# A change to a kernel

A Trainium2 kernel in raw Bass. Each change is traced through the code before it is run; then its result is given, and at the end why.

## The inputs

From the reference program:

~~~python
kernel_name = 'mk_conv_attn_hybrid_d2_conv_nchw256_r4_436eb7'
~~~

The reference program's inputs, by name, type and shape:

~~~text
x: float32 [16, 64, 16, 16]
L0_conv_W1: float32 [64, 64]
L0_conv_b1: float32 [64]
L0_conv_Wl: float32 [9, 256, 128]
L0_conv_bl: float32 [9, 128]
L0_conv_Wr: float32 [9, 256, 128]
L0_conv_Wf: float32 [128, 256]
L0_conv_bf: float32 [256]
L0_conv_W2: float32 [64, 64]
L0_conv_b2: float32 [64]
L1_attn_W_in: float32 [64, 256]
L1_attn_b_in: float32 [256]
L1_attn_W_conv: float32 [128, 128]
L1_attn_b_conv: float32 [128]
L1_attn_A_log: float32 [128, 16]
L1_attn_W_bc: float32 [128, 32]
L1_attn_b_bc: float32 [32]
L1_attn_W_dt: float32 [128, 128]
L1_attn_b_dt: float32 [128]
L1_attn_W_out: float32 [128, 64]
L1_attn_b_out: float32 [64]
L1_ffn_Wr: float32 [64, 8]
L1_ffn_br: float32 [8]
L1_ffn_ln_g: float32 [8, 64]
L1_ffn_ln_b: float32 [8, 64]
L1_ffn_W1: float32 [8, 64, 256]
L1_ffn_b1: float32 [8, 256]
L1_ffn_W2: float32 [8, 256, 64]
L1_ffn_b2: float32 [8, 64]
~~~

## The kernel

This version passes the check below. Parts that the changes do not touch are left out, as marked.

~~~python
import concourse.bass as bass
from concourse import mybir
from contextlib import ExitStack
B, D, HW = 16, 64, 256
HALF = B // 2
G = HALF
T = 2 * HW
HID, NODES, NE = 128, 64, 9
NODE = {"A": (0, 32), "B": (32, 48), "C": (48, 64)}
EDGES = [("A", "B"), ("B", "A"), ("A", "C"), ("C", "A"), ("B", "C"), ("C", "B"), ("A", "A"), ("B", "B"), ("C", "C")]
INNER, ST = 128, 16
BLK = INNER // ST
NBLK = INNER // BLK
SLOTS = NBLK // 2
CHUNKS = 4
# ... lines 16 to 21 stand in the diff
for _name, _n in (("b1", EXP * KC), ("bl", NE), ("b_in", 2), ("b_conv", 1), ("b_dt", 1),
                  ("b_out", 1), ("b2", EXP), ("cb2", 1), ("ln_g", EXP), ("ln_b", EXP)):
    R[_name] = _at
# ... lines 25 to 31 stand in the diff
prep1 cols_ev wmt_ev a_exp a_neg a_selx prep2 wz bz b1c wbr ffn_g ffn_h ffn_l
cen1 sq1 var1 ln1 rs1 xn1 z_mm g_mm xc sg
dtz_mm b_mm c_rep_mm sp_abs sp_exp sp_ln sp_relu cs dt u dt_out u_out dt_in0 dt_in1 dhi dlo dt_pe u_in0 u_in1 u_in2 u_in3 col0 aexp
bm scan cm ysum
yg po t1 cen2 sq2 var2 ln2 rs2 lnq rq tn xn2 xh2 xl2
lg lgb m1 dd ex s1 ms1 o1 e2 m2 s2 s2r ms2 o2 den rden num wt wn wtr wtc wt_out wb0 wb1 wb2
f1 gl f2 me acc out_sem""".split()
def rep(ap, axis, n):
    v = ap.unsqueeze(axis)
    return v.broadcast_to([*v.shape[:axis], n, *v.shape[axis + 1:]])
def build(nc, x, cW1, cb1, Wl, bl, Wr, Wf, bf, cW2, cb2, W_in, b_in, W_conv, b_conv, A_log, W_bc, b_bc,
          W_dt, b_dt, W_out, b_out, fWr, fbr, ln_g, ln_b, W1, b1, W2, b2, out):
# ... lines 44 to 46 left out
    AX = mybir.AxisListType.X
    dt_dram = nc.dram_tensor("dt_scratch", (2, BLK, NBLK, T), fp32, kind="Internal").ap()
    u_dram = nc.dram_tensor("u_scratch", (2, BLK, NBLK, T), fp32, kind="Internal").ap()
    w_dram = nc.dram_tensor("w_scratch", (2, 2 * EXP, HW), fp32, kind="Internal").ap()
    ctx = ExitStack()
    with ctx:
        def sb(name, shape, dt=fp32):
            return ctx.enter_context(nc.sbuf_tensor(name, shape, dt))
        S = {n: ctx.enter_context(nc.semaphore(n)) for n in SEMS}
        def since(eng, name, count):
            if count <= 0:
                return
            eng.wait_ge(S[name], count)
        def so_far(g, ahead):
            return min(g + ahead, G)
# ... lines 62 to 72 left out
        ident = sb("ident", [128, 128])
# ... lines 74 to 76 left out
        gsel = sb("gsel", [128, NBLK])
# ... lines 78 to 85 left out
        cols = sb("cols", [128, NROWS])
# ... lines 87 to 95 left out
        Aneg = sb("Aneg", [128, NBLK])
        Aexp = sb("Aexp", [128, NBLK])
# ... lines 98 to 105 left out
        W2s = sb("W2s", [128, EXP, KC, D])
        b1c = sb("b1c", [128, EXP * KC])
# ... lines 108 to 117 left out
        av = sb("av", [128, NBLK, T])
        ub = sb("ub", [128, NBLK, T])
        RING = 8
        hs = sb("hs", [128, RING, 2, T])
        ygs = sb("ygs", [128, T])
        t1 = sb("t1s", [128, 2, HW])
        sq2 = sb("sq2s", [128, HW])
        rs2 = sb("rs2s", [128, HW])
        rqs = sb("rqs", [128, HW])
# ... lines 127 to 132 stand in the diff
        wbs = sb("wbs", [128, EXP, HW])
        hb = sb("hb", [128, 4, T])
        mes = sb("mes", [128, 4, HW])
        acc = sb("accs", [128, 2, HW])
        def within(buf, at, shape):
            n = 1
            for d in shape:
                n *= d
            names = "abcd"[:len(shape)]
            view = buf[:, at:at + n]
            if len(shape) > 1:
                view = view.rearrange("p (" + " ".join(names) + ") -> p " + " ".join(names), **dict(zip(names[1:], shape[1:])))
            return view, at + n
        gn = hs[:, :, :, :].rearrange("p a b t -> p (a b t)")[:, 0:HALF * HW].rearrange("p (b f) -> p b f", b=HALF)
        buf0 = av[:, :, :].rearrange("p m t -> p (m t)")
        buf1 = ub[:, :, :].rearrange("p m t -> p (m t)")
        sel0 = hs[:, RING - 1, :, :].rearrange("p a t -> p (a t)")[:, 0:4 * 128].rearrange("p (m n) -> p m n", m=4)
        B0 = hs[:, RING - 2, 0, :]
        W1g = wbs[:, :, :]
        W1r = hb[:, :, :].rearrange("p r t -> p (r t)").rearrange("p (e f) -> p e f", e=EXP)
        Wrs_raw, at = within(buf0, 0, [NE, 2, HID])
        Wls, at = within(buf0, at, [NE, 2, HID])
# ... lines 155 to 160 stand in the diff
        Asel, at = within(buf1, at, [ST, BLK])
        cb1s, at = within(buf1, at, [NODES])
        cW1bd, at = within(buf1, at, [2 * NODES])
        rows, at = within(buf1[0:NROWS], at, [128])
        assert at <= NBLK * T
        P = ctx.enter_context(nc.psum_tensor("P", [128, 8, 512], fp32))
        BB = 2
        XD, XA, XB, XC, YS = 3, 4, 5, 6, 7
        v = nc.vector
        a_ = nc.scalar
        pe = nc.tensor
        gp = nc.gpsimd
        chances = P[:, XC, 64:64 + 4 * EXP].rearrange("p (c e) -> p c e", e=EXP)
        def gbank(g):
            return XC if g < 2 else XB
# ... lines 176 to 201 left out
                    sp_.wait_ge(S["dt_out"], 16 * (g + 1))
                if 4 * c not in BY_PE:
                    sp_.dma_start(av[:, 4 * c:4 * c + 4, :], rep(dt_dram[p][:, 4 * c:4 * c + 4, :], 0, ST)).then_inc(S[f"dt_in{c}"], 16)
                if c == (g == 0):
                    sp_.wait_ge(S["u_out"], 16 * (g + 1))
                sp_.dma_start(ub[:, 4 * c:4 * c + 4, :], rep(u_dram[p][:, 4 * c:4 * c + 4, :], 0, ST)).then_inc(S[f"u_in{c}"], 16)
        def sp_weights(sp_, g):
# ... lines 209 to 215 stand in the diff
                                  rep(w_dram[g % 2][EXP * h + lo:EXP * h + hi, :], 0, 64)).then_inc(S[f"wb{r}"], 16)
        def sp_out(sp_, g, p):
            sp_.wait_ge(S["acc"], EXP * (g + 1))
            for h in range(2):
                sp_.dma_start(ov[h, :, g:g + 1, :], acc[64 * h:64 * h + 64, p:p + 1, :]).then_inc(S["out_sem"], 16)
        @block.sync
        def _(sp_):
# ... lines 223 to 236 left out
            def row(name, ap, off=0):
                sp_.dma_start(rows[R[name] + off:R[name] + off + ap.shape[0], 0:ap.shape[-1]], ap).then_inc(S["ld_rows"], 16)
            row("b1", b1.rearrange("e (k f) -> (e k) f", f=128))
            row("bl", bl)
            sp_.dma_start(rows[R["b_in"]:R["b_in"] + 1, :], b_in[0:INNER].unsqueeze(0)).then_inc(S["ld_rows"], 16)
            sp_.dma_start(rows[R["b_in"] + 1:R["b_in"] + 2, :].rearrange("p (q c e) -> p q c e", q=4, c=4),
                          b_in[INNER:2 * INNER].rearrange("(c q e) -> q c e", c=4, q=4).unsqueeze(0)).then_inc(S["ld_rows"], 16)
            row("b_conv", b_conv.unsqueeze(0))
            row("b_dt", b_dt.unsqueeze(0))
            sp_.dma_start(bbc[:, :], b_bc.rearrange("(a s) -> a s", a=2)).then_inc(S["ld_rows"], 16)
            for h in range(2):
# ... lines 248 to 253 stand in the diff
            for h in range(2):
                sp_.dma_start(W1r[64 * h:64 * h + 64, :, :], W1.rearrange("e d n -> d e n")).then_inc(S["ld_ffn"], 16)
            sp_.dma_start(W2s[:, :, :, :], W2.rearrange("e (k p) d -> p e k d", p=128)).then_inc(S["ld_dup"], 16)
            for h in range(2):
                sp_.dma_start(Wrt[64 * h:64 * h + 64, h, :], fWr).then_inc(S["ld_dup"], 16)
            sp_.dma_start(brs[:, :], rep(fbr, 0, 128)).then_inc(S["ld_dup"], 16)
            for g in range(2):
# ... lines 261 to 269 left out
        def step_input(eng, by, g, p):
# ... lines 271 to 274 left out
            by.tensor_tensor(dts[:, p, :], rl[:, :], sp[:, :], ALU.add).then_inc(S["dt"], 1)
            eng.wait_ge(S["dt"], g + 1)
            by.tensor_tensor(u[:, :], dts[:, p, :], xc[:, p, :], ALU.mult).then_inc(S["u"], 1)
        def pool_restart(eng, g, c):
            if 4 * c not in BY_PE:
                since(eng, f"dt_in{c}", loads(c, g))
            gp.memset(av[:, 4 * c:4 * c + 4, :].rearrange("p m (h f) -> p m h f", h=2)[:, :, :, 0:1], 0.0).then_inc(S["col0"], 1)
        def pool_slot(eng, g, p, n):
            eng.wait_ge(S["scan"], SLOTS * g + n + 1)
            if n == 0:
                eng.wait_ge(S["cs"], g + 1)
            at = (SLOTS * g + n) % RING
# ... lines 287 to 293 stand in the diff
            else:
                eng.wait_ge(S["acc"], EXP * g + e)
                prev = acc[:, p, :]
            gp.tensor_tensor(acc[:, p, :], prev, mes[:, e % 4, :], ALU.add).then_inc(S["acc"], 1)
        def pool_dlo(eng, g):
            eng.wait_ge(S["dhi"], g + 1)
            gp.tensor_tensor(D2[0:64, :], dts[64:128, g % 2, :], D2[64:128, :], ALU.subtract).then_inc(S["dlo"], 1)
        def pool_x2(eng, g):
# ... lines 302 to 304 left out
            since(eng, "acc", EXP * g)
            gp.tensor_tensor(X2[64:128, :], xnt2[:, :], X2[0:64, :], ALU.subtract).then_inc(S["xl2"], 1)
        def pool_router(eng, g):
            eng.wait_ge(S["xl2"], g + 1)
            eng.wait_ge(S["o2"], g + 1)
            gp.tensor_tensor(rt[:, 9], rt[:, 8], rep(rv[:, 2], 2, EXP), ALU.mult).then_inc(S["num"], 1)
            eng.wait_ge(S["num"], g + 1)
            gp.tensor_tensor(rt[:, 10], rt[:, 9], rt[:, 4], ALU.add).then_inc(S["wt"], 1)
            eng.wait_ge(S["wt"], g + 1)
            eng.wait_ge(S["rden"], g + 1)
            since(eng, "wtr", 2 * g)
            gp.tensor_tensor(rt[:, 11], rt[:, 10], rep(rv[:, 5], 2, EXP), ALU.mult).then_inc(S["wn"], 1)
        @block.gpsimd
        def _(eng):
            gp.memset(cW1bd[:, :], 0.0).then_inc(S["k_cw1"], 1)
            gp.memset(ident[:, :], 0.0).then_inc(S["k_zero"], 1)
            gp.memset(avg_m[:, :], 0.0).then_inc(S["k_zero"], 1)
            gp.memset(cW2bd[:, :], 0.0).then_inc(S["k_zero"], 1)
            gp.memset(Wrt[:, :, :], 0.0).then_inc(S["k_zero"], 1)
# ... lines 324 to 329 stand in the diff
            for h in range(2):
                gp.memset(avg_m[64 * h:64 * h + 64, 64 * h:64 * h + 64], 1.0 / D).then_inc(S["k_misc"], 1)
            eng.wait_ge(S["k_misc"], 2)
            gp.affine_select(out=ident[:, :], in_=ident[:, :], compare_op=ALU.not_equal, fill=1.0, base=0,
                             pattern=[[-1, 128]], channel_multiplier=1).then_inc(S["k_ident"], 1)
            pv = pair_m[:, :].rearrange("p (a b) -> p a b", b=2)
            gp.affine_select(out=pv, in_=pv, compare_op=ALU.is_ge, fill=0.0, base=0,
                             pattern=[[-2, 64], [0, 2]], channel_multiplier=1).then_inc(S["k_sel"], 1)
            gp.affine_select(out=gsel[:, :], in_=gsel[:, :], compare_op=ALU.is_ge, fill=0.0, base=0,
                             pattern=[[-BLK, NBLK]], channel_multiplier=1).then_inc(S["k_sel"], 1)
            eng.wait_ge(S["k_sel"], 2)
            gp.affine_select(out=pv, in_=pv, compare_op=ALU.is_ge, fill=0.0, base=1,
                             pattern=[[2, 64], [0, 2]], channel_multiplier=-1).then_inc(S["k_sel"], 1)
            gp.affine_select(out=gsel[:, :], in_=gsel[:, :], compare_op=ALU.is_ge, fill=0.0, base=BLK - 1,
                             pattern=[[BLK, NBLK]], channel_multiplier=-1).then_inc(S["k_sel"], 1)
            gp.memset(epst[:, :], EPS).then_inc(S["k_misc"], 1)
            gp.memset(eps2t[:, :], EPS * EPS).then_inc(S["k_misc"], 1)
            gp.memset(onet[:, :], 1.0).then_inc(S["k_misc"], 1)
            for e in range(EXP):
                gp.memset(rank[:, :, e:e + 1], float(EXP - e)).then_inc(S["k_misc"], 1)
            eng.wait_ge(S["k_ident"], 1)
            gp.tensor_tensor(cen_m[:, :], ident[:, :], avg_m[:, :], ALU.subtract).then_inc(S["k_misc"], 1)
            for k, m in enumerate(BY_PE):
                gp.tensor_tensor(selD[:, k, :].rearrange("p (s e) -> p s e", e=BLK), rep(ident[:, BLK * k:BLK * k + BLK], 1, ST),
                                 rep(ident[:, BLK * m:BLK * m + BLK], 1, ST), ALU.add).then_inc(S["k_seld"], 1)
            for m in range(4):
                gp.tensor_copy(sel0[:, m, :].rearrange("p (s e) -> p s e", e=BLK),
                               rep(ident[:, BLK * m:BLK * m + BLK], 1, ST)).then_inc(S["k_sel0"], 1)
            eng.wait_ge(S["ld_wr"], 32)
            for ti, t in enumerate("ABC"):
                e0, e1, e2 = node_edges(t)
                gp.tensor_tensor(Wrsum[:, ti], Wrs_raw[:, e0], Wrs_raw[:, e1], ALU.add).then_inc(S["wrs_ready"], 1)
            eng.wait_ge(S["wrs_ready"], 3)
            for ti, t in enumerate("ABC"):
                gp.tensor_tensor(Wrsum[:, ti], Wrsum[:, ti], Wrs_raw[:, node_edges(t)[2]], ALU.add).then_inc(S["wrs_ready"], 1)
            eng.wait_ge(S["ld_ffn"], 32)
            eng.wait_ge(S["cols_ev"], 1)
            gp.tensor_tensor(W1g[:, :, :], W1r[:, :, :], rep(cols[:, R["ln_g"]:R["ln_g"] + EXP], 2, FH),
                             ALU.mult).then_inc(S["ffn_g"], 1)
            eng.wait_ge(S["ffn_h"], 1)
            gp.tensor_tensor(W1L[:, :, :], W1g[:, :, :], W1H[:, :, :], ALU.subtract).then_inc(S["ffn_l"], 1)
# ... lines 371 to 376 left out
            def body(i, p, nxt, nxt2, prev):
                q = 1 - p
                def weighted(lo):
                    if prev is not None:
                        for e in range(lo, lo + 2):
# ... lines 382 to 387 left out
                if nxt is not None:
                    step_input(eng, gp, nxt, q)
# ... lines 390 to 399 left out
                if nxt is not None:
                    eng.wait_ge(S["cm"], SLOTS * i + 6)
                    if prev is not None:
                        eng.wait_ge(S["acc"], EXP * prev + 4)
# ... lines 404 to 421 left out
        def act_lnA1(eng, g, bank=XD):
            eng.wait_ge(S["cen1"], g + 1)
            since(eng, "var1", g)
            a_.activation(sq[:, :], P[:, bank, 0:HW], ACT.Square).then_inc(S["sq1"], 1)
        def act_lnA2(eng, g, bank=XD):
            eng.wait_ge(S["var1"], g + 1)
            since(eng, "xn1", g)
            a_.activation(rs[:, :], P[:, bank, HW:T], ACT.Ln, bias=epst[:, 0:1]).then_inc(S["ln1"], 1)
            eng.wait_ge(S["ln1"], g + 1)
            a_.activation(rs[:, :], rs[:, :], ACT.Exp, scale=-0.5).then_inc(S["rs1"], 1)
        def act_siluz(eng, g):
# ... lines 433 to 436 left out
            a_.activation(xc[:, g % 2, :], P[:, XA, :], ACT.Silu, bias=bz[:, 0:1]).then_inc(S["xc"], 1)
        def act_silug(eng, g):
            eng.wait_ge(S["g_mm"], g + 1)
            since(eng, "yg", g - 2)
            a_.activation(sg[:, g % 3, :], P[:, gbank(g), :], ACT.Silu, bias=cols[:, R["b_in"] + 1:R["b_in"] + 2]).then_inc(S["sg"], 1)
        def act_abs(eng, g):
            eng.wait_ge(S["dtz_mm"], g + 1)
            since(eng, "dt", g)
            a_.activation(sp[:, :], P[:, XA, :], ACT.Abs, bias=cols[:, R["b_dt"]:R["b_dt"] + 1]).then_inc(S["sp_abs"], 1)
        def act_softplus(eng, g):
            eng.wait_ge(S["sp_abs"], g + 1)
            a_.activation(sp[:, :], sp[:, :], ACT.Exp, scale=-1.0).then_inc(S["sp_exp"], 1)
            eng.wait_ge(S["sp_exp"], g + 1)
            a_.activation(sp[:, :], sp[:, :], ACT.Ln, bias=onet[:, 0:1]).then_inc(S["sp_ln"], 1)
        def act_c(eng, g, p, bank=XC):
            eng.wait_ge(S["c_rep_mm"], g + 1)
            since(eng, "cm", SLOTS * (g - 1))
            a_.activation(Cs[:, p, :], P[:, bank, :], ACT.Identity, bias=bbcol[:, 1:2]).then_inc(S["cs"], 1)
        def act_dhi(eng, g):
            eng.wait_ge(S["dt"], g + 1)
            since(eng, "dt_pe", len(BY_PE) * g)
            a_.activation(D2[64:128, :], dts[64:128, g % 2, :], ACT.Copy).then_inc(S["dhi"], 1)
        def act_decay(eng, g, *blocks):
            for m in blocks:
                steps = av[:, m, :].rearrange("p (h f) -> p h f", h=2)[:, :, 1:HW]
                if m in BY_PE:
                    eng.wait_ge(S["dt_pe"], len(BY_PE) * g + BY_PE.index(m) + 1)
                    since(eng, "scan", SLOTS * (g - 1) + m // 2 + 1)
                    dt_of = P[:, (YS, XA)[m % 2], :].rearrange("p (h f) -> p h f", h=2)[:, :, 1:HW]
                elif g == 0 and m < 4:
                    eng.wait_ge(S["pdt"], m + 1)
                    dt_of = P[:, (YS, XB)[m % 2], :].rearrange("p (h f) -> p h f", h=2)[:, :, 1:HW]
# ... lines 469 to 472 left out
                a_.activation(steps, dt_of, ACT.Exp, scale=Aneg[:, m:m + 1]).then_inc(S["aexp"], 1)
        def act_lnF1(eng, g):
            eng.wait_ge(S["cen2"], g + 1)
            since(eng, "var2", g)
            a_.activation(sq2[:, :], P[:, XB, 0:HW], ACT.Square).then_inc(S["sq2"], 1)
        def act_rs2(eng, g):
            a_.activation(rs2[:, :], P[:, XB, HW:T], ACT.Ln, bias=epst[:, 0:1]).then_inc(S["ln2"], 1)
        def act_rq(eng, g):
            a_.activation(rqs[:, :], P[:, XB, HW:T], ACT.Ln, scale=1.0 + EPS, bias=eps2t[:, 0:1]).then_inc(S["lnq"], 1)
        def act_rs2_exp(eng, g):
            eng.wait_ge(S["ln2"], g + 1)
            a_.activation(rs2[:, :], rs2[:, :], ACT.Exp, scale=-0.5).then_inc(S["rs2"], 1)
        def act_rq_exp(eng, g):
            eng.wait_ge(S["lnq"], g + 1)
            a_.activation(rqs[:, :], rqs[:, :], ACT.Exp, scale=-0.5).then_inc(S["rq"], 1)
# ... lines 488 to 499 left out
                act_rs2(eng, g)
                act_rq_exp(eng, g)
                act_rs2_exp(eng, g)
        def act_router(eng, g):
            eng.wait_ge(S["dd"], g + 1)
            a_.activation(chances, rt[:, 1], ACT.Exp).then_inc(S["ex"], 1)
# ... lines 506 to 512 stand in the diff
        def act_gelu(eng, g, p):
            for r in (2 * p, 2 * p + 1):
                eng.wait_ge(S["f1"], EXP * KC * g + r + 1)
                since(eng, "f2", EXP * KC * g + max(r - 3, 0))
                a_.activation(hb[:, r % 4, :], P[:, (XA, XB)[r % 2], :], ACT.Gelu, bias=b1c[:, r:r + 1]).then_inc(S["gl"], 1)
        @block.scalar
        def _(eng):
# ... lines 520 to 523 left out
            a_.preload_act_table_set("natural_log_exp_and_others")
            eng.wait_ge(S["k_misc"], 4)
            eng.wait_ge(S["gn_var"], 1)
            a_.activation(gvar[:, :], P[:, 0, 2 * HALF:3 * HALF], ACT.Ln, bias=epst[:, 0:1]).then_inc(S["gn_ln"], 1)
            eng.wait_ge(S["gn_ln"], 1)
            a_.activation(grs[:, :], gvar[:, :], ACT.Exp, scale=-0.5).then_inc(S["gn_rs"], 1)
            eng.wait_ge(S["prep1"], 4)
            eng.wait_ge(S["wmt_ev"], 2)
            a_.activation(Aexp[:, :], P[:, 7, 192:192 + NBLK], ACT.Exp).then_inc(S["a_exp"], 1)
            eng.wait_ge(S["r_add"], 3)
            for b in (0, HALF // 2):
                part = rT[:, :, :].rearrange("p (h b) n -> p h b n", h=2)[:, :, b:b + HALF // 2, :]
                a_.activation(part, part, ACT.Relu, scale=1.0 / 3.0).then_inc(S["r_ready"], 1)
            eng.wait_ge(S["ffn_g"], 1)
            a_.activation(W1H[:, :, :], W1g[:, :, :], ACT.Copy).then_inc(S["ffn_h"], 1)
            def body(i, p, nxt, nxt2, prev):
# ... lines 540 to 562 left out
                if prev is not None:
                    a_.preload_act_table_set("gelu_and_others")
# ... lines 565 to 570 left out
                if nxt2 is not None:
                    a_.preload_act_table_set("silu_and_others")
                    act_siluz(eng, nxt2)
                    act_silug(eng, nxt2)
                a_.preload_act_table_set("natural_log_exp_and_others")
# ... lines 576 to 584 left out
            a_.preload_act_table_set("silu_and_others")
            act_siluz(eng, 0)
            a_.preload_act_table_set("natural_log_exp_and_others")
# ... lines 588 to 590 left out
            a_.activation(B0, P[:, BB, :], ACT.Identity, bias=bbcol[:, 0:1]).then_inc(S["b0"], 1)
# ... lines 592 to 597 left out
            a_.preload_act_table_set("silu_and_others")
# ... lines 599 to 601 left out
            a_.preload_act_table_set("natural_log_exp_and_others")
# ... lines 603 to 610 left out
            a_.preload_act_table_set("gelu_and_others")
# ... lines 612 to 617 left out
        def dve_slot(eng, g, n):
# ... lines 619 to 621 left out
            if g == 0 and n < 2:
                eng.wait_ge(S["pu"], 2 * n + 2)
                eng.wait_ge(S["b0"], 1)
                v.tensor_tensor(ring, ring, rep(B0, 1, 2), ALU.mult).then_inc(S["bm"], 1)
            else:
# ... lines 627 to 629 left out
                v.scalar_tensor_tensor(out=ring, in0=rep(P[:, BB, :], 1, 2), scalar=bbcol[:, 0:1], in1=ub[:, 2 * n:2 * n + 2, :],
                                       op0=ALU.add, op1=ALU.mult).then_inc(S["bm"], 1)
            eng.wait_ge(S["bm"], SLOTS * g + n + 1)
            eng.wait_ge(S["aexp"], NBLK * g + 2 * n + 2)
# ... lines 634 to 636 left out
            v.tensor_tensor_scan(hs[:, (SLOTS * g + n) % RING].rearrange("p a t -> p (a t)"), av[:, 2 * n:2 * n + 2, :].rearrange("p a t -> p (a t)"),
                                 ring.rearrange("p a t -> p (a t)"), 0.0, ALU.mult, ALU.add).then_inc(S["scan"], 1)
        def dve_xn(eng, g, bank=XD):
            eng.wait_ge(S["rs1"], g + 1)
            since(eng, "g_mm", g)
            v.tensor_tensor(xnt[:, :], P[:, bank, 0:HW], rs[:, :], ALU.mult).then_inc(S["xn1"], 1)
        def dve_relu(eng, g):
            bdt = cols[:, R["b_dt"]:R["b_dt"] + 1]
            eng.wait_ge(S["sp_abs"], g + 1)
            since(eng, "u_out", 16 * g)
            if g == 1:
                eng.wait_ge(S["pu"], 4)
            v.tensor_scalar(rl[:, :], P[:, XA, :], bdt, 0.0, ALU.add, ALU.max).then_inc(S["sp_relu"], 1)
        def dve_gate(eng, g):
# ... lines 651 to 653 left out
            v.tensor_tensor(ygs[:, :], P[:, YS, :], sg[:, g % 3, :], ALU.mult).then_inc(S["yg"], 1)
        def dve_t1(eng, g, p):
            eng.wait_ge(S["po"], g + 1)
            v.scalar_tensor_tensor(out=t1[:, p, :], in0=P[:, XC, 0:HW], scalar=cols[:, R["b_out"]:R["b_out"] + 1],
                                   in1=res[:, slice(g * HW, g * HW + HW)], op0=ALU.add, op1=ALU.add).then_inc(S["t1"], 1)
        def dve_lnF(eng, g):
            eng.wait_ge(S["rs2"], g + 1)
            since(eng, "lg", 2 * g)
            v.tensor_tensor(tns[:, :], P[:, XB, 0:HW], rs2[:, :], ALU.mult).then_inc(S["tn"], 1)
        def dve_xn2(eng, g, between=None):
            eng.wait_ge(S["rq"], g + 1)
            since(eng, "xl2", g)
            for h in range(2):
                q = slice(64 * h, 64 * h + 64)
                v.tensor_tensor(xnt2[:, HW * h:HW * h + HW], P[q, XB, 0:HW], rqs[q, :], ALU.mult).then_inc(S["xn2"], 1)
            if between is not None:
                between()
            since(eng, "f1", EXP * KC * g)
            for h in range(2):
                q = slice(64 * h, 64 * h + 64)
                if h == 1 and between is None:
                    dve_router1(eng, g)
                v.tensor_tensor(X2[0:64, HW * h:HW * h + HW], P[q, XB, 0:HW], rqs[q, :], ALU.mult).then_inc(S["xh2"], 1)
        def dve_router1(eng, g):
            logits = P[:, XC, 0:4 * EXP].rearrange("p (c e) -> p c e", e=EXP)
            eng.wait_ge(S["lg"], 2 * (g + 1))
            v.tensor_reduce(rv[:, 0], logits, AX, ALU.max).then_inc(S["m1"], 1)
            eng.wait_ge(S["m1"], g + 1)
            since(eng, "ex", g)
            v.tensor_tensor(rt[:, 1], logits, rep(rv[:, 0], 2, EXP), ALU.subtract).then_inc(S["dd"], 1)
        def dve_router2(eng, g, norm=None):
            bc = lambda k: rep(rv[:, k], 2, EXP)
            ranked = P[:, XC, 128:128 + 4 * EXP].rearrange("p (c e) -> p c e", e=EXP)
            eng.wait_ge(S["ex"], g + 1)
            since(eng, "wn", g)
            v.scalar_tensor_tensor(out=ranked, in0=chances, scalar=1.0, in1=rank[:, :, :], op0=ALU.is_ge, op1=ALU.mult).then_inc(S["s1"], 1)
            eng.wait_ge(S["s1"], g + 1)
            v.tensor_reduce(rv[:, 1], ranked, AX, ALU.max).then_inc(S["ms1"], 1)
            eng.wait_ge(S["ms1"], g + 1)
            v.tensor_tensor(rt[:, 4], ranked, bc(1), ALU.is_equal).then_inc(S["o1"], 1)
            eng.wait_ge(S["o1"], g + 1)
            v.scalar_tensor_tensor(out=rt[:, 5], in0=rt[:, 4], scalar=-2.0, in1=chances, op0=ALU.mult, op1=ALU.add).then_inc(S["e2"], 1)
            eng.wait_ge(S["e2"], g + 1)
            v.tensor_reduce(rv[:, 2], rt[:, 5], AX, ALU.max).then_inc(S["m2"], 1)
# ... lines 698 to 700 left out
            v.tensor_tensor(rt[:, 6], rt[:, 5], bc(2), ALU.is_equal).then_inc(S["s2"], 1)
            v.tensor_scalar(rv[:, 4], rv[:, 2], 1.0, None, ALU.add).then_inc(S["den"], 1)
            eng.wait_ge(S["s2"], g + 1)
            v.tensor_tensor(rt[:, 7], rt[:, 6], rank[:, :, :], ALU.mult).then_inc(S["s2r"], 1)
            eng.wait_ge(S["den"], g + 1)
            v.reciprocal(rv[:, 5], rv[:, 4]).then_inc(S["rden"], 1)
            eng.wait_ge(S["s2r"], g + 1)
            v.tensor_reduce(rv[:, 3], rt[:, 7], AX, ALU.max).then_inc(S["ms2"], 1)
# ... lines 709 to 721 stand in the diff
            for b in range(HALF):
                if b % (HALF // 2) == 0:
                    eng.wait_ge(S["ld_x%d" % (b // (HALF // 2))], 32)
                v.bn_stats(stats[:, b, :], rv3[:, b, :]).then_inc(S["gn_stat"], 1)
            eng.wait_ge(S["gn_stat"], HALF)
            for b in range(HALF):
                v.bn_aggr(mv[:, b, :], stats[:, b, :]).then_inc(S["gn_agg"], 1)
# ... lines 729 to 732 left out
            v.tensor_tensor(gdev[:, 0, :], mv[:, :, 0], gmean[:, :], ALU.subtract).then_inc(S["gn_dev"], 1)
            eng.wait_ge(S["gn_dev"], 2)
            v.tensor_tensor(gdev[:, 0, :], gdev[:, 0, :], gdev[:, 0, :], ALU.mult).then_inc(S["gn_dsq"], 1)
            eng.wait_ge(S["gn_dsq"], 1)
            v.tensor_tensor(gdev[:, 1, :], gdev[:, 0, :], mv[:, :, 1], ALU.add).then_inc(S["gn_dsq"], 1)
            eng.wait_ge(S["gn_rs"], 1)
            for b in range(HALF):
                v.tensor_scalar(gn[:, b, :], rv3[:, b, :], gmean[:, b:b + 1], grs[:, b:b + 1], ALU.subtract, ALU.mult).then_inc(S["gn_out"], 1)
            eng.wait_ge(S["k_ident"], 1)
            v.tensor_reduce(mask8[:, :], ident[:, :].rearrange("p (j e) -> p e j", e=BLK), AX, ALU.add).then_inc(S["k_mask"], 1)
            eng.wait_ge(S["ld_wssm"], 160)
            eng.wait_ge(S["k_mask"], 1)
            v.tensor_tensor(Asel[:, :, :], rep(Als[:, :], 2, BLK), rep(mask8[:, :], 1, ST), ALU.mult).then_inc(S["a_selx"], 1)
            def features(fh):
                for c in range(2):
                    eng.wait_ge(S["ht_mm"], 2 * fh + c + 1)
                    v.tensor_tensor(hT[:, fh].rearrange("p (h b) n -> p b h n", h=2)[:, 4 * c:4 * c + 4],
                                    P[:, 2 * fh + c, :].rearrange("p (b h n) -> p b h n", h=2, n=NODES),
                                    rep(rep(cb1s[:, :], 1, 2), 1, 4), ALU.add).then_inc(S["ht_ev"], 1)
# ... lines 752 to 757 left out
            for ti, t in enumerate("ABC"):
                lo, hi = NODE[t]
                for fh in range(2):
                    v.tensor_reduce(mu[:, ti, fh, :], hT[:, fh, :, lo:hi], AX, ALU.add).then_inc(S["mu_ready"], 1)
            eng.wait_ge(S["mu_ready"], 6)
            for ti, t in enumerate("ABC"):
                lo, hi = NODE[t]
                v.tensor_scalar(mu[:, ti], mu[:, ti], 1.0 / (hi - lo), None, ALU.mult).then_inc(S["mu_ready"], 1)
            eng.wait_ge(S["prep1"], 4)
            v.tensor_copy(bbcol[:, :], P[:, 7, 208:210]).then_inc(S["bbcol"], 1)
            v.tensor_copy(cols[:, :], P[:, 7, 0:NROWS]).then_inc(S["cols_ev"], 1)
# ... lines 769 to 771 left out
            for ti, t in enumerate("ABC"):
                e0, e1, e2 = (R["bl"] + i for i in node_edges(t))
                v.tensor_tensor(blsum[:, ti:ti + 1], cols[:, e0:e0 + 1], cols[:, e1:e1 + 1], ALU.add).then_inc(S["bls_ready"], 1)
            eng.wait_ge(S["bls_ready"], 3)
            for ti, t in enumerate("ABC"):
                e2 = R["bl"] + node_edges(t)[2]
                v.tensor_tensor(blsum[:, ti:ti + 1], blsum[:, ti:ti + 1], cols[:, e2:e2 + 1], ALU.add).then_inc(S["bls_ready"], 1)
# ... lines 779 to 781 left out
            for h in range(2):
                q = slice(64 * h, 64 * h + 64)
# ... lines 784 to 786 left out
            v.tensor_tensor(bz[:, :], P[:, 7, 128:129], cols[:, R["b_conv"]:R["b_conv"] + 1], ALU.add).then_inc(S["bz"], 1)
            eng.wait_ge(S["a_exp"], 1)
            v.tensor_scalar(Aneg[:, :], Aexp[:, :], -1.0, None, ALU.mult).then_inc(S["a_neg"], 1)
            for i in range(2):
                v.tensor_copy(Wrep[:, i], rep(Wbcs[:, ST * i:ST * i + ST], 2, BLK)).then_inc(S["wbr"], 1)
            for ti, t in enumerate("ABC"):
                eng.wait_ge(S["c_mm"], 3)
                v.tensor_scalar(cT[:, ti, :], P[:, 6, B * ti:B * ti + B], blsum[:, ti:ti + 1], None, ALU.add).then_inc(S["c_ev"], 1)
            eng.wait_ge(S["c_ev"], 3)
            eng.wait_ge(S["o_mm"], 3)
            for ti, t in enumerate("ABC"):
                lo, hi = NODE[t]
                n = hi - lo
                bank, at = ((4, 0), (5, 0), (5, B * n))[ti]
                v.tensor_tensor(rT[:, :, lo:hi], P[:, bank, at:at + B * n].rearrange("p (b n) -> p b n", n=n),
                                rep(cT[:, ti, :], 2, n), ALU.add).then_inc(S["r_add"], 1)
            eng.wait_ge(S["k_zero"], 7)
# ... lines 804 to 809 stand in the diff
                eng.wait_ge(S["out_mm"], c + 1)
                v.tensor_tensor(gn[:, 2 * c:2 * c + 2, :], P[:, c, :].rearrange("p (b f) -> p b f", f=HW),
                                rep(bfs[:, :], 1, 2), ALU.add).then_inc(S["out_ev"], 1)
            def residual(c):
                eng.wait_ge(S["y_mm"], c + 1)
                v.scalar_tensor_tensor(out=res[:, 512 * c:512 * c + 512], in0=P[:, MIXED[c], :], scalar=cols[:, R["cb2"]:R["cb2"] + 1],
                                       in1=res[:, 512 * c:512 * c + 512], op0=ALU.add, op1=ALU.add).then_inc(S["res_ready"], 1)
# ... lines 817 to 822 left out
            outputs(3)
            dve_relu(eng, 0)
            step_input(eng, v, 0, 0)
            residual(2)
            residual(3)
            def body(i, p, nxt, nxt2, prev):
                q = 1 - p
# ... lines 830 to 836 stand in the diff
                if prev is not None:
                    dve_gate(eng, prev)
                if i > 0 and nxt is not None:
                    dve_relu(eng, nxt)
                if prev is not None:
                    dve_t1(eng, prev, q)
                dve_slot(eng, i, 1)
# ... lines 844 to 850 left out
                if i == 0:
                    eng.wait_ge(S["prep2"], 3)
                    v.tensor_tensor(b1c[:, :], P[:, XB, 0:EXP * KC], cols[:, R["b1"]:R["b1"] + EXP * KC], ALU.add).then_inc(S["b1c"], 1)
# ... lines 854 to 863 left out
                if nxt is None:
# ... lines 865 to 867 left out
                    v.tensor_tensor(last, last, rep(Cs[:, p, :], 1, 2), ALU.mult).then_inc(S["cm"], 1)
                experts(6)
            for i in range(G):
                body(i, i % 2, i + 1 if i + 1 < G else None, i + 2 if i + 2 < G else None, i - 1 if i > 0 else None)
            dve_gate(eng, G - 1)
            dve_t1(eng, G - 1, 1)
            dve_xn2(eng, G - 1, lambda: dve_lnF(eng, G - 1))
            eng.wait_ge(S["xh2"], 2 * G)
# ... lines 876 to 882 stand in the diff
            if k == 0:
                since(eng, "yg", g)
                eng.wait_ge(S["aexp"], NBLK * g + 15)
            for q in range(4):
                n = 2 * k + q // 2
                last = pe.matmul(P[32 * q:32 * q + 32, YS, :], selS[:, k, :], hs[:, (SLOTS * g + n) % RING, q % 2, :],
# ... lines 889 to 895 stand in the diff
            pe.matmul(P[:, bank, HW:T], avg_m[:, :], sq[:, :], start=True, stop=True).then_inc(S["var1"], 1)
        def pe_projz(eng, g):
            eng.wait_ge(S["xn1"], g + 1)
            since(eng, "sp_relu", g)
            if g == 1:
                eng.wait_ge(S["cs"], 1)
            since(eng, "aexp", NBLK * (g - 1))
            since(eng, "gl", EXP * KC * (g - 2) - 1)
# ... lines 904 to 906 left out
        def pe_projg(eng, g):
# ... lines 908 to 910 left out
            since(eng, "gl", EXP * KC * (g - 2))
# ... lines 912 to 920 left out
            pe.matmul(P[:, BB, :], Wrep[:, 0].rearrange("p s e -> p (s e)"), xc[:, g % 2, :], start=True, stop=True).then_inc(S["b_mm"], 1)
        def pe_c(eng, g, bank=XC):
            if bank == XC:
                eng.wait_ge(S["sg"], g + 1)
            else:
                eng.wait_ge(S["sp_relu"], g + 1)
            since(eng, "t1", g - 1)
# ... lines 928 to 934 stand in the diff
            last.then_inc(S["po"], 1)
        def pe_cenF(eng, g, p):
            eng.wait_ge(S["t1"], g + 1)
            since(eng, "gl", EXP * KC * g)
            pe.matmul(P[:, XB, 0:HW], cen_m[:, :], t1[:, p, :], start=True, stop=True).then_inc(S["cen2"], 1)
        def pe_varF(eng, g):
            eng.wait_ge(S["sq2"], g + 1)
            pe.matmul(P[:, XB, HW:T], avg_m[:, :], sq2[:, :], start=True, stop=True).then_inc(S["var2"], 1)
        def pe_spread(eng, g, m):
# ... lines 944 to 946 left out
            elif m == 9:
                eng.wait_ge(S["sp_relu"], so_far(g, 2))
            else:
                eng.wait_ge(S["aexp"], NBLK * g + m - 1)
            pe.matmul(P[:, (YS, XA)[m % 2], :], selD[:, m - BY_PE[0], :], D2[:, :],
                      start=True, stop=True).then_inc(S["dt_pe"], 1)
        def pe_dt0(eng, m):
            if m >= 2:
                eng.wait_ge(S["aexp"], m - 1)
            pe.matmul(P[:, (YS, XB)[m % 2], :], sel0[:, m, :], dts[:, 0, :], start=True, stop=True).then_inc(S["pdt"], 1)
        def pe_u0(eng, m):
            pe.matmul(P[:, m % 2, :], sel0[:, m, :], u[:, :], start=True, stop=True).then_inc(S["pu"], 1)
        def pe_router(eng, g):
            eng.wait_ge(S["cs"], so_far(g, 3))
            pe.matmul(P[:, XC, 0:4 * EXP], ident[:, :], rep(brs[:, :], 1, 4), start=True, stop=False).then_inc(S["lgb"], 1)
            eng.wait_ge(S["tn"], g + 1)
            for q in range(2):
                pe.matmul(P[:, XC, 2 * EXP * q:2 * EXP * q + 2 * EXP], tns[:, 128 * q:128 * q + 128],
# ... lines 965 to 974 stand in the diff
                eng.wait_ge(S["xl2"], g + 1)
                eng.wait_ge(S["sp_relu"], so_far(g, 2))
                eng.wait_ge(S["aexp"], NBLK * so_far(g, 2))
            if r >= 2:
                eng.wait_ge(S["gl"], EXP * KC * g + r - 1)
            bank = (XA, XB)[r % 2]
            pe.matmul(P[:, bank, :], W1H[:, e, 128 * k:128 * k + 128], X2[:, :], start=True, stop=False)
            pe.matmul(P[:, bank, :], W1L[:, e, 128 * k:128 * k + 128], X2[:, :], start=False, stop=True).then_inc(S["f1"], 1)
        def pe_f2(eng, g, r):
# ... lines 984 to 998 stand in the diff
                pe_f1(eng, g, 2 * p)
                pe_f1(eng, g, 2 * p + 1)
            if p > 0:
                pe_f2(eng, g, 2 * p - 2)
                pe_f2(eng, g, 2 * p - 1)
        def pe_warm(eng, n, bank=YS):
# ... lines 1005 to 1007 left out
        def _(eng):
# ... lines 1009 to 1027 left out
            pe.transpose(P[:, 7, 0:NROWS], rows[:, :], ident[0:NROWS, 0:NROWS]).then_inc(S["prep1"], 1)
            eng.wait_ge(S["ld_wssm"], 160)
            pe.transpose(P[:, 7, 128:192], Wins[0:64, 0:128], ident[0:64, 0:64]).then_inc(S["prep1"], 1)
            eng.wait_ge(S["a_selx"], 1)
            pe.matmul(P[:, 7, 192:192 + NBLK], Asel[:, :, :].rearrange("p s e -> p (s e)"), gsel[:, :], start=True, stop=True).then_inc(S["prep1"], 1)
            eng.wait_ge(S["bbx"], 1)
            pe.transpose(P[:, 7, 208:210], bbx[:, :, :].rearrange("p s e -> p (s e)"), ident[0:2, 0:2]).then_inc(S["prep1"], 1)
            eng.wait_ge(S["wrs_ready"], 6)
            eng.wait_ge(S["ht_ev"], 4)
            for ti, t in enumerate("ABC"):
                lo, hi = NODE[t]
                n = hi - lo
                bank, at = ((4, 0), (5, 0), (5, B * n))[ti]
                for fh in range(2):
                    last = pe.matmul(P[:, bank, at:at + B * n], Wrsum[:, ti, fh, :], hT[:, fh, :, lo:hi], start=(fh == 0), stop=(fh == 1))
# ... lines 1043 to 1046 left out
            pe.matmul(P[:, 7, 128:129], Wcv[:, :], cols[:, R["b_in"]:R["b_in"] + 1], start=True, stop=True).then_inc(S["prep2"], 1)
# ... lines 1048 to 1087 left out
            eng.wait_ge(S["k_sel0"], 4)
# ... lines 1089 to 1107 left out
            eng.wait_ge(S["aexp"], 4)
            eng.wait_ge(S["ld_ffn"], 32)
            for e in range(EXP):
                for k in range(KC):
                    last = pe.matmul(P[:, XB, KC * e + k:KC * e + k + 1], W1r[0:64, e, 128 * k:128 * k + 128],
                                     cols[0:64, R["ln_b"] + e:R["ln_b"] + e + 1], start=True, stop=True)
# ... lines 1114 to 1116 left out
            def body(i, p, nxt, nxt2, prev):
                q = 1 - p
                if prev is not None:
                    pe_po(eng, prev)
                pe_spread(eng, i, 8)
                pe_spread(eng, i, 9)
                if prev is not None:
                    pe_cenF(eng, prev, q)
# ... lines 1125 to 1131 stand in the diff
                if nxt is not None:
                    pe_c(eng, nxt)
                pe_spread(eng, i, 12)
                if nxt2 is not None:
                    pe_cenA(eng, nxt2)
                if prev is not None:
                    pe_router(eng, prev)
# ... lines 1139 to 1160 left out
                    pe_b(eng, nxt)
                if nxt2 is not None:
                    pe_dtz(eng, nxt2)
                for k in range(4):
                    if k == 3 and nxt is None:
                        pe_warm(eng, 10, XB)
                    pe_sum(eng, i, k)
# ... lines 1168 to 1173 stand in the diff
            pe_po(eng, G - 1)
            pe_warm(eng, 2)
            pe_cenF(eng, G - 1, 1)
            pe_warm(eng, 4)
            pe_varF(eng, G - 1)
            pe_warm(eng, 6)
            pe_router(eng, G - 1)
# ... lines 1181 to 1189 left out
_INS = [('x', 'x'), ('L0_conv_W1', 'cW1'), ('L0_conv_b1', 'cb1'), ('L0_conv_Wl', 'Wl'), ('L0_conv_bl', 'bl'),
# ... lines 1191 to 1195 left out
        ('L1_ffn_W2', 'W2'), ('L1_ffn_b2', 'b2')]
# ... lines 1197 to 1211 left out
~~~

## The check

Each version is built for the chip and then run in the instruction-level simulator with its race detector on. The run must end, and the outputs must be finite and agree with the reference within bounds. A version can fail by a data race, a semaphore race, a deadlock, NaN or inf, wrong values, a read of memory that it has not written, or a refusal by the build. The simulator fills memory that was never written with NaN and refuses most reads of bytes that still belong to an earlier tile. The race detector takes semaphore waits and drains, with what follows from them, as order. Queue order serves between TensorE's matmuls and transposes, except in the row-tile case below; on another engine it does not order a compute instruction's write after an earlier compute instruction's read, whatever the distance. It also counts as data races, when nothing orders them, two engines on one PSUM bank and 32-partition quadrant, reads included; two matmuls from different row tiles of one tiling mode into one bank and quadrant; and two Pool instructions in which different Q7 cores both read or both write the same 16 partitions, the cores being counted from each operand's start partition. A wait on an engine's compute instruction covers its earlier compute instructions. Most reads of SBUF or PSUM bytes last written under another tensor's name are refused, padding included.

## Change 1, to the kernel above

~~~diff
--- before.py
+++ after.py
@@ -16,6 +16,7 @@
 BY_PE = (8, 9, 10, 11, 12, 13, 14, 15)
 EXP, FH = 8, 256
 KC = FH // 128
+PAIRS = EXP // 2
 NROWS = EXP * KC + NE + 2 + 1 + 1 + 1 + EXP + 1 + EXP + EXP
 EPS = 1e-5
 R, _at = {}, 0
@@ -25,7 +26,7 @@
     _at += _n
 assert _at == NROWS
 SEMS = """ld_x0 ld_x1 ld_rows ld_wgn ld_wr ld_wl ld_wf ld_wssm ld_ffn ld_dup
-pdt pu k_sel0 b0
+pdt pu k_sel0 b0 ld_b2 k_b2 b2a b2b b2m b2l bias
 gn_stat gn_agg gn_avg gn_dev gn_dsq gn_var gn_ln gn_rs gn_out
 k_zero k_ident k_sel k_misc k_selu k_seld k_mask k_cw1 bbx bbcol
 ht_mm ht_ev mu_ready wrs_ready o_mm c_mm bls_ready c_ev r_add r_ready out_mm out_ev y_mm res_ready
@@ -127,6 +128,8 @@
         tns = sb("tns", [128, HW])
         xnt2 = sb("xnt2", [64, T])
         X2 = sb("X2", [128, T], f32r)
+        b2t = sb("b2t", [128, EXP, 128], f32r)
+        b2mask = sb("b2mask", [128, 2, 6])
         rt = sb("rt", [128, 12, 4, EXP])
         rv = sb("rv", [128, 8, 4])
         wT = sb("wT", [2 * EXP, HW])
@@ -155,6 +158,11 @@
         hT, at = within(buf0, at, [2, B, NODES])
         Wrsum, at = within(buf1, 0, [3, 2, HID])
         rT, at = within(buf1, at, [B, NODES])
+        b2all, at = within(buf1, at, [128])
+        b2hi, at = within(buf1, at, [128])
+        b2st, b2hi = b2all[64:128], b2hi[64:128].bitcast(f32r)
+        b2w = b2t[64:128, 0:4, :]
+        b2sel = b2t[64:128, 4:8, :].rearrange("p e f -> p (e f)")
         Wfs, at = within(buf1, at, [HW])
         bfs, at = within(buf1, at, [HW])
         Wcv, at = within(buf1, at, [INNER])
@@ -209,7 +217,7 @@
             sp_.wait_ge(S["wt_out"], 16 * (g + 1))
             if g == 0:
                 sp_.wait_ge(S["ffn_l"], 1)
-            since(sp_, "me", EXP * g)
+            since(sp_, "me", PAIRS * g)
             for r, (lo, hi) in enumerate(((0, 2), (2, 4), (4, 8))):
                 for h in range(2):
                     sp_.dma_start(wbs[64 * h:64 * h + 64, lo:hi, :],
@@ -248,6 +256,10 @@
                 for name, ap in (("b_out", b_out.unsqueeze(0)), ("b2", b2), ("cb2", cb2.unsqueeze(0)), ("ln_g", ln_g), ("ln_b", ln_b)):
                     n = ap.shape[0]
                     sp_.dma_start(rows[R[name]:R[name] + n, 64 * h:64 * h + 64], ap).then_inc(S["ld_rows"], 16)
+            sp_.wait_ge(S["k_b2"], 1)
+            for k in range(2):
+                for h in range(2):
+                    sp_.dma_start(b2st[32 * k:32 * k + EXP, 64 * h:64 * h + 64], b2).then_inc(S["ld_b2"], 16)
             sp_.wait_ge(S["k_zero"], 7)
             for h in range(2):
                 sp_.dma_start(cW2bd[64 * h:64 * h + 64, 64 * h:64 * h + 64], cW2).then_inc(S["ld_wf"], 16)
@@ -287,7 +299,7 @@
             gp.tensor_tensor(hs[:, at, :, :], hs[:, at, :, :],
                              rep(Cs[:, p, :], 1, 2), ALU.mult).then_inc(S["cm"], 1)
         def pool_acc(eng, g, p, e):
-            eng.wait_ge(S["me"], EXP * g + e + 1)
+            eng.wait_ge(S["me"], PAIRS * g + e // 2 + 1)
             if e == 0:
                 since(eng, "out_sem", 32 * g)
                 prev = t1[:, p, :]
@@ -324,6 +336,7 @@
             gp.memset(pair_m[:, :], 0.5).then_inc(S["k_zero"], 1)
             gp.memset(gsel[:, :], 1.0).then_inc(S["k_zero"], 1)
             gp.memset(selS[:, :, :], 0.0).then_inc(S["k_zero"], 1)
+            gp.memset(b2all, 0.0).then_inc(S["k_b2"], 1)
             gp.memset(Wzs[:, :, :], 0.0).then_inc(S["k_zero"], 1)
             gp.memset(Wgs[:, :, :], 0.0).then_inc(S["k_zero"], 1)
             eng.wait_ge(S["k_zero"], 9)
@@ -506,7 +519,7 @@
         def act_wt(eng, g):
             eng.wait_ge(S["wtr"], 2 * (g + 1))
             since(eng, "wt_out", 16 * g)
-            a_.activation(wT[:, :], P[0:2 * EXP, XD, 0:HW], ACT.Copy).then_inc(S["wtc"], 1)
+            a_.activation(wT[:, :], P[0:2 * EXP, YS, 0:HW], ACT.Copy).then_inc(S["wtc"], 1)
             eng.wait_ge(S["wtc"], g + 1)
             since(eng, "wb2", 32 * (g - 1))
             eng.dma_start(w_dram[g % 2], wT[:, :]).then_inc(S["wt_out"], 16)
@@ -709,13 +722,12 @@
             eng.wait_ge(S["ms2"], g + 1)
             v.tensor_tensor(rt[:, 8], rt[:, 7], bc(3), ALU.is_equal).then_inc(S["o2"], 1)
         def dve_expert(eng, g, e):
-            if e % 2 == 0:
-                eng.wait_ge(S["f2"], EXP * KC * g + 2 * KC * (e // 2 + 1))
-                eng.wait_ge(S[f"wb{min(e // 2, 2)}"], 32 * (g + 1))
-            since(eng, "acc", EXP * g + max(e - 3, 0))
-            v.scalar_tensor_tensor(out=mes[:, e % 4, :], in0=P[:, (XC, XD)[e // 2 % 2], HW * (e % 2):HW * (e % 2) + HW],
-                                   scalar=cols[:, R["b2"] + e:R["b2"] + e + 1], in1=wbs[:, e, :],
-                                   op0=ALU.add, op1=ALU.mult).then_inc(S["me"], 1)
+            j = e // 2
+            eng.wait_ge(S["f2"], EXP * KC * g + 2 * KC * (j + 1))
+            eng.wait_ge(S[f"wb{min(j, 2)}"], 32 * (g + 1))
+            since(eng, "acc", EXP * g + max(e - 2, 0))
+            v.tensor_tensor(mes[:, 2 * (j % 2):2 * (j % 2) + 2, :].rearrange("p e f -> p (e f)"), P[:, (XC, XD)[j % 2], :],
+                            wbs[:, e:e + 2, :].rearrange("p e f -> p (e f)"), ALU.mult).then_inc(S["me"], 1)
         @block.vector
         def _(eng):
             rv3 = res[:, :].rearrange("p (b f) -> p b f", b=HALF)
@@ -804,6 +816,22 @@
             for k in range(4):
                 v.tensor_copy(selS[:, k, BLK * k:BLK * k + BLK], mask8[:, :]).then_inc(S["k_selu"], 1)
             eng.wait_ge(S["k_sel"], 4)
+            eng.wait_ge(S["ld_b2"], 64)
+            low = slice(64, 128)
+            pairs = lambda at: ident[low, at:at + EXP].rearrange("p (j k) -> p j k", k=2)
+            for k in range(2):
+                v.tensor_reduce(b2mask[low, k, 0:4], pairs(64 + 32 * k), AX, ALU.add).then_inc(S["b2a"], 1)
+            v.tensor_copy(b2hi, b2st).then_inc(S["b2a"], 1)
+            v.tensor_reduce(b2mask[low, 0, 4:5], ident[low, 64:128].rearrange("p (j k) -> p k j", k=2)[:, 1:2, :], AX, ALU.add).then_inc(S["b2a"], 1)
+            eng.wait_ge(S["b2a"], 4)
+            v.tensor_tensor(b2mask[low, 0, 0:4], b2mask[low, 0, 0:4], b2mask[low, 1, 0:4], ALU.add).then_inc(S["b2m"], 1)
+            v.tensor_scalar(b2mask[low, 0, 5:6], b2mask[low, 0, 4:5], -1.0, 1.0, ALU.mult, ALU.add).then_inc(S["b2m"], 1)
+            v.tensor_tensor(b2st[32:64], b2st[32:64], b2hi[32:64], ALU.subtract).then_inc(S["b2m"], 1)
+            eng.wait_ge(S["b2m"], 3)
+            for j in range(4):
+                v.tensor_scalar(b2w[:, j, :], b2st, b2mask[low, 0, j:j + 1], None, ALU.mult).then_inc(S["b2l"], 1)
+            for k in range(2):
+                v.tensor_copy(b2sel[:, HW * k:HW * k + HW], b2mask[low, 0, 5 - k:6 - k].broadcast_to([64, HW])).then_inc(S["b2l"], 1)
             eng.wait_ge(S["ld_wf"], 64)
             eng.wait_ge(S["ht_mm"], 4)
             def outputs(c):
@@ -830,7 +858,6 @@
                 def experts(lo):
                     if prev is not None:
                         dve_expert(eng, prev, lo)
-                        dve_expert(eng, prev, lo + 1)
                 dve_slot(eng, i, 0)
                 if i == 0:
                     dve_xn(eng, 1)
@@ -876,7 +903,7 @@
             v.tensor_tensor(X2[64:128, :], xnt2[:, :], X2[0:64, :], ALU.subtract).then_inc(S["xl2"], 1)
             dve_router1(eng, G - 1)
             dve_router2(eng, G - 1)
-            for e in range(EXP):
+            for e in range(0, EXP, 2):
                 dve_expert(eng, G - 1, e)
         def pe_sum(eng, g, k):
             eng.wait_ge(S["cm"], SLOTS * g + 2 * k + 2)
@@ -889,7 +916,7 @@
                                  start=(k == 0), stop=(k == 3))
             last.then_inc(S["ysum"], 1)
         def pe_cenA(eng, g, bank=XD):
-            since(eng, "me", EXP * (g - 3))
+            since(eng, "me", PAIRS * (g - 3))
             pe.matmul(P[:, bank, 0:HW], cen_m[:, :], res[:, slice(g * HW, g * HW + HW)], start=True, stop=True).then_inc(S["cen1"], 1)
         def pe_varA(eng, g, bank=XD):
             eng.wait_ge(S["sq1"], g + 1)
@@ -928,7 +955,7 @@
             pe.matmul(P[:, bank, :], Wrep[:, 1].rearrange("p s e -> p (s e)"), xc[:, g % 2, :], start=True, stop=True).then_inc(S["c_rep_mm"], 1)
         def pe_po(eng, g):
             eng.wait_ge(S["yg"], g + 1)
-            since(eng, "me", EXP * g)
+            since(eng, "me", PAIRS * g)
             eng.wait_ge(S["sg"], so_far(g, 3))
             for h in range(2):
                 last = pe.matmul(P[64 * h:64 * h + 64, XC, 0:HW], Wouts[:, :], ygs[:, HW * h:HW * h + HW], start=True, stop=True)
@@ -965,10 +992,9 @@
                           Wrt[:, :, :].rearrange("p h e -> p (h e)"), start=False, stop=(q == 1)).then_inc(S["lg"], 1)
         def pe_wt(eng, g):
             eng.wait_ge(S["wn"], g + 1)
-            eng.wait_ge(S["xn1"], so_far(g, 4))
-            since(eng, "me", EXP * g)
+            eng.wait_ge(S["aexp"], NBLK * so_far(g, 2))
             for q in range(2):
-                pe.transpose(P[0:2 * EXP, XD, 128 * q:128 * q + 128], rt[:, 11, 2 * q:2 * q + 2, :].rearrange("p h e -> p (h e)"), ident[:, :]).then_inc(S["wtr"], 1)
+                pe.transpose(P[0:2 * EXP, YS, 128 * q:128 * q + 128], rt[:, 11, 2 * q:2 * q + 2, :].rearrange("p h e -> p (h e)"), ident[:, :]).then_inc(S["wtr"], 1)
         def pe_f1(eng, g, r):
             e, k = r // KC, r % KC
             if r == 0:
@@ -984,15 +1010,17 @@
             e, k = r // KC, r % KC
             eng.wait_ge(S["gl"], EXP * KC * g + r + 1)
             pair = r // (2 * KC)
-            if r == 0:
-                eng.wait_ge(S["e2"], g + 1)
-            if r == 2 * KC:
-                eng.wait_ge(S["wtc"], g + 1)
-            if r % (2 * KC) == 0 and pair >= 2:
-                eng.wait_ge(S["me"], EXP * g + 2 * (pair - 1))
+            if r % (2 * KC) == 0:
+                if r == 0:
+                    eng.wait_ge(S["e2"], g + 1)
+                if r == 2 * KC:
+                    eng.wait_ge(S["xn1"], so_far(g, 4))
+                if pair >= 2:
+                    eng.wait_ge(S["me"], PAIRS * g + pair - 1)
+                pe.matmul(P[:, (XC, XD)[pair % 2], :], b2w[:, pair, :], b2sel, start=True, stop=False).then_inc(S["bias"], 1)
             for h in range(2):
                 last = pe.matmul(P[64 * h:64 * h + 64, (XC, XD)[pair % 2], HW * (e % 2):HW * (e % 2) + HW], W2s[:, e, k, :],
-                                 hb[:, r % 4, HW * h:HW * h + HW], start=(k == 0), stop=(k == KC - 1))
+                                 hb[:, r % 4, HW * h:HW * h + HW], start=False, stop=(k == KC - 1 and e % 2 == 1))
             last.then_inc(S["f2"], 1)
         def pe_pair(eng, g, p):
             if p < EXP:
@@ -1125,7 +1153,7 @@
                 pe_spread(eng, i, 10)
                 if prev is not None:
                     eng.wait_ge(S["xn1"], so_far(prev, 3))
-                    since(eng, "me", EXP * prev)
+                    since(eng, "me", PAIRS * prev)
                     pe_warm(eng, 2, XD)
                     pe_varF(eng, prev)
                 pe_spread(eng, i, 11)
@@ -1168,6 +1196,7 @@
             for i in range(G):
                 if i == 1:
                     eng.wait_ge(S["ld_dup"], 64)
+                    eng.wait_ge(S["b2l"], 6)
                     eng.wait_ge(S["ffn_l"], 1)
                     eng.wait_ge(S["b1c"], 1)
                 body(i, i % 2, i + 1 if i + 1 < G else None, i + 2 if i + 2 < G else None, i - 1 if i > 0 else None)
~~~

### Trace

1. The diff, hunk by hunk.
- `PAIRS = 4`, and new semaphores `ld_b2 k_b2 b2a b2b b2m b2l bias`.
- New SBUF: `b2t` [128,8,128] f32r (4096 bytes a partition) and `b2mask` [128,2,6] (48 bytes).
- New views `b2all`, `b2hi` in `buf1`, which move `Wfs` and all later views up by 256 elements.
- `me` counts pairs in `sp_weights`, `pool_acc`, `pe_cenA`, `pe_po`, the warm-up and `pe_f2`.
- SP loads `b2` four times; Pool clears `b2all`.
- `act_wt` and `pe_wt` move from XD to YS, with a new `aexp` wait.
- `dve_expert` handles a pair without the bias.
- DVE builds `b2w` and `b2sel`.
- `pe_f2` opens each pair with a bias matmul and loses its `wtc` wait.
- PE waits `b2l` 6 at i=1.

2. `buf1` layout. `Wrsum` is 0–768, `rT` 768–1792, `b2all` 1792–1920, `b2hi` 1920–2048, `Wfs` 2048–2304, `bfs` to 2560, `Wcv` to 2688, `Asel` to 2816, `cb1s` to 2880, `cW1bd` to 3008, `rows` to 3136, against 8192. Do the first `u_in1` loads (elements 2048–4096) now overwrite `Wfs` while PE reads it? They sit behind `sp_.wait_ge(S["u_out"], ...)`, hence behind `u` of group 0. DVE issues `step_input(eng, v, 0, 0)` after `outputs(3)`, which waits `out_mm` 4. All output matmuls are therefore finished. The DVE reads of `b2all`/`b2hi` are also earlier than that `u`. `assert at <= NBLK * T` holds.

3. Loading b2. Pool's `gp.memset(b2all, 0.0)` raises `k_b2`; SP waits 1, then issues 4 DMAs of 16, and DVE waits `ld_b2` 64. Rows 64–71 and 96–103 hold b2 in both column halves, and the other rows are zero. Does SP's new wait cycle with Pool? The printed memsets before it wait on nothing, and the next SP wait, `k_zero` 7, is met by earlier memsets: ident, avg_m, cW2bd, Wrt, pair_m, gsel, selS. No cycle appears.

4. Building the operands. Four instructions raise `b2a`: two mask reductions, the copy to `b2hi`, the odd-parity reduction. The wait is 4. Mask j has ones at 64+2j, 65+2j, and, after the add, at 96+2j, 97+2j. Column 4 is odd parity, column 5 is 1 minus that.
`b2st[32:64] - b2hi[32:64]` starts at partition 96 for both inputs and the output, so no quadrant mismatch arises. It overwrites bytes that the copy read, after the `b2a` wait. `b2m` reaches 3 and is awaited; `b2l` reaches 4+2=6.
Rows 64–71 of `b2w` round to the high part and rows 96–103 carry the remainder, so the sum keeps b2's precision. Half 0 of `b2sel` is column 5 (even), half 1 column 4 (odd), matching `HW * (e % 2)`. All 64 rows of each operand are written, and `b2b` is simply unused. `ident` was already awaited through `k_ident`.

5. PE bias group. PE waits `b2l` 6 at i=1, before the first body with a `prev`. For pair 0, `start=True` with 128 output partitions and 512 columns clears and fills XC in all four quadrants. The Trainium skill states that a later matmul without the first flag adds where the bit is set, so all eight `start=False` matmuls of the pair accumulate. The stop flag is absent on the even expert's columns, but the odd expert's last matmuls in the same bank carry it; the skill states that the last flag has no observable effect on hardware.

6. Is the bias matmul an illegal row-tile mix? Its K is 64 at partitions 64–127 with M 128; the f2 matmuls have K 128 and M 64. These are different tiling modes, and the f2 form spans all rows. The check names different row tiles of one mode. Of the other printed K=64, M=128 matmuls and transposes, the one on `W1r[0:64]` writes XB and the one on `Wins[0:64, 0:128]` writes bank 7, not XC or XD. Both bias operands are f32r, written as such by DVE, and the 512 columns fill one bank. No violation is visible.

7. XC at r=0: the bias now writes columns 256–511 earlier than expert 1 did. Is a reader pending? `pe_c(nxt)` filled the whole bank, and `pe_router` waits `cs >= min(g+3, G)`, which for prev=0, i=1 is 3, covering nxt=2. The last PSUM reader of the router is the `e2` instruction, awaited at r=0. `s2` and later read `rt`. This closes.

8. XD at r=4: `xn1 >= min(g+4, G)`. For prev=0 the latest `pe_cenA` is group 3, so 4 is the exact count, and `dve_xn` is XD's last reader there. The old `pe_wt` already waited for this value earlier in the chain leading to the first weighted expert, so no new circular demand follows. Pair 2 waits `me` 4g+1 and pair 3 waits 4g+2, which are pairs 0 and 1 of the same banks.

9. Expert counts. g=0: DVE runs e=0,2,4,6 with f2 waits 4,8,12,16 and `wb` 0,1,2,2. `mes` slots are 0–1, 2–3, 0–1, 2–3. The `acc` waits are 0,0,2,4; for g=3: 24,24,26,28. Each reuse follows the Pool reads of those slots. Pool waits `me` 4g+e//2+1: 1,1,2,2,3,3,4,4. Last group g=7 ends at 32. `sp_weights` at g waits 4g, all reads of the former `wbs`. `pe_cenA(i+2)` waits 4(i-1)=4·prev, so XD is free. In `body`, `experts(lo)` drops only `lo+1`. These agree.

10. YS for the weights. In body i with prev=i-1, `pe_wt` waits `aexp >= 16·(i+1)`, so every decay read of YS is complete; `dve_gate(prev)` was awaited by `pe_po` through `yg`. Does that wait deadlock? The position of `pe_wt`, and of `act_wt` among the decays, is in left-out lines. `pe_f1` at r=0 demands the same `aexp` count, which makes the spreads before f1 necessary, but does not fix `pe_wt`'s place.

11. With the `wtc` wait gone, may `pe_sum(i,0)` overwrite YS while ACT reads it? `pe_sum` itself waits only `cm`, `yg`, `aexp`. However, f2 pair 2 waits `me` 4g+1; DVE's pair 0 waits `wb0`; SP waits `wt_out`; ACT's DMA waits `wtc`. Thus any PE instruction behind f2 pair 2 is ordered after the read. For nxt2 present, `pe_projz` also waits `gl` 16·i−1, and that gelu waits 11 f2 instructions, which include the first of pair 2. `pe_dtz(nxt2)` precedes the sums. For i=6 and 7 the order of pairs against sums is left out, though `pe_warm(eng, 10, XB)` before k=3 is consistent with pairs finished. In the tail, `pe_warm` uses YS by default; the printed ones precede `pe_router`, so precede `pe_wt`. Later ones, if any, are unseen.

12. The SBUF total cannot be formed. The printed semaphore names stay under the 256 on the core, of which some are reserved.

13. Weighing: no printed line yields a fault. The riskiest access is ACT's read of YS without a following `wtc` wait on PE; it closes through `eng.wait_ge(S["me"], PAIRS * g + pair - 1)` and the `wb0`–`wt_out`–`wtc` chain. Residual risks are the unseen place of `pe_wt` (deadlock) and unseen YS users (race). The forecast is a pass.

Verdict before the run: it passes the check (chance of passing: 78 in 100).

### Result

The version passed the check. It also gave the right result on a Trainium2 chip.

## Why change 1 passed

A near version deadlocked:

~~~text
DeadlockException: Deadlock detected!
simulate(): machine quiescent with 42 timeline(s) still parked — deadlock:
  core 0 I-1293: parked on SemWait { wait: SyncWait { sync_type: semaphore, id: 244, ant_name: Some("f1"), wait_mode: sem_ge_imm, wait_value: Some(29), wait_reg: None }, receive_overhead_ns: 4 }
  core 0 I-162: parked on SemWait { wait: SyncWait { sync_type: semaphore, id: 247, ant_name: Some("me"), wait_mode: sem_ge_imm, wait_value: Some(8), wait_reg: None }, receive_overhead_ns: 0 }
  core 0 I-2427: parked on SemWait { wait: SyncWait { sync_type: semaphore, id: 241, ant_name: Some("wb0"), wait_mode: sem_ge_imm, wait_value: Some(64), wait_reg: None }, receive_overhead_ns: 11 }
[cut]
~~~

From that version to this one:

~~~diff
--- before.py
+++ after.py
@@ -218,5 +218,5 @@
             if g == 0:
                 sp_.wait_ge(S["ffn_l"], 1)
-            since(sp_, "me", EXP * g)
+            since(sp_, "me", PAIRS * g)
             for r, (lo, hi) in enumerate(((0, 2), (2, 4), (4, 8))):
                 for h in range(2):
~~~

The change makes `me` rise once per pair, 4 per group instead of 8, so every wait on it must be rescaled. The place that the near version missed is `sp_weights`, kept right here by `since(sp_, "me", PAIRS * g)`.

At g=1 that line asks for 4. Group 0's four `dve_expert` calls bring `me` to exactly 4, so SP then loads group 1's weights into `wbs`.

The near version keeps `since(sp_, "me", EXP * g)`, which asks for 8 at g=1. The message fits: I-162 is parked on `me` 8, and I-2427 on `wb0` 64, which is `32 * (g + 1)` for g=1 in `dve_expert`. `me` cannot pass 4 until group 1's first expert runs; that expert needs `wb0` 64; and `wb0` 64 needs the DMAs behind SP's wait. The cycle is closed on every schedule. The wait on `f1` 29 is group 1, r=12 (16+12+1) in `act_gelu`; likely it is downstream, since `pe_f2` for pair 2 needs `me` 5.

The rule comes from the code: a wait must not exceed the increments possible before it. The other `me` waits are rescaled likewise: `pool_acc`, `pe_cenA`, `pe_po`, `pe_f2` and the one before `pe_varF`.

The trace in hindsight. The forecast was right. Step 9 decided it: it ran `me` through `pool_acc`, `sp_weights` and `pe_cenA`, and 4 per group with 32 at the end recounts correctly. Step 3 also holds: "ident, avg_m, cW2bd, Wrt, pair_m, gsel, selS" meet `k_zero` 7 earlier. That is the right seven, and the last of them, `selS`, directly precedes the `b2all` memset. Steps 10 and 11 rested on left-out lines: the place of `pe_wt`, of `act_wt`, and of the last bodies' pairs against sums. The pass settles those doubts for the simulator, and the correct result on the chip is a separate observation.

To carry over. When a change makes one instruction do the work of two and so halves a semaphore's increments, recompute every wait on that semaphore, including those on a DMA-issuing queue, and check that each threshold is reachable before the work it gates.
